# A change to a kernel

A Trainium2 kernel in raw Bass. Each change is traced through the code before it is run; then its result is given, and at the end why.

## The inputs

From the reference program:

~~~python
kernel_name = 'mk_lm_tower_d1_tok_ids4096_r4_4f096e'
~~~

The reference program's inputs, by name, type and shape:

~~~text
x: int32 [8, 512]
L0_tok_probs: float32 [8]
L0_tok_E_in: float32 [8, 50257, 32]
L0_tok_W_out: float32 [8, 1024, 32]
L0_attn_in_proj_w: float32 [1024, 4096]
L0_attn_conv_w: float32 [2048, 4]
L0_attn_conv_b: float32 [2048]
L0_attn_x_proj_w: float32 [96, 2048]
L0_attn_dt_proj_w: float32 [2048, 64]
L0_attn_dt_bias: float32 [2048]
L0_attn_A_log: float32 [2048, 16]
L0_attn_D_param: float32 [2048]
L0_attn_out_proj_w: float32 [1024, 2048]
L0_attn_dt_ln_w: float32 [64]
L0_attn_B_ln_w: float32 [16]
L0_attn_C_ln_w: float32 [16]
L0_ffn_W: float32 [1024, 1024]
L0_ffn_b: float32 [1024]
L0_ffn_A: float32 [64, 1024]
L0_ffn_B: float32 [1024, 64]
L0_ffn_gate_w: float32 [4, 1024]
L0_ffn_gate_b: float32 [4]
~~~

## The kernel

This version passes the check below. Parts that the changes do not touch are left out, as marked.

~~~python
from contextlib import ExitStack
import concourse.bass as bass
from concourse import mybir
ALU = mybir.AluOpType
ACT = mybir.ActivationFunctionType
AX = mybir.AxisListType
F32 = mybir.dt.float32
I32 = mybir.dt.int32
P = 128
TB = 4
GT = 4
HB = 2
# ... lines 13 to 15 left out
STEPS = 64
SLOTS = 4 * STEPS
# ... lines 18 to 27 left out
X_SLOT = {4 * (25 + c) + 3: c for c in range(16)}
XP_SLOT = {4 * (29 + 2 * q) + m: (q, m) for q in range(8) for m in range(4)}
BCT_SLOT = 4 * 47 + 3
Z_SLOT = {36: 4, 37: 5, 74: 6, 75: 7, 78: 8, 79: 9, 83: 10, 84: 11, 198: 12, 199: 13, 202: 14, 203: 15,
# ... lines 32 to 40 stand in the diff
A_RS = {4 * (h + 21) + 2: tp for tp, h in HALVES}
A_FL = {4 * (h + 23) + 2: tp for tp, h in HALVES}
# ... lines 43 to 50 stand in the diff
V_S = {4 * h + (42, 80)[half]: (tp, half) for tp, h in HALVES for half in range(2)}
V_M = {4 * (h + 20) + 1: tp for tp, h in HALVES}
V_SC = {4 * (h + 23) + 3: tp for tp, h in HALVES}
V_CH = {4 * (h + 24) + 3: tp for tp, h in HALVES}
V_ADD = {4 * h + (109, 126)[half]: (tp, half) for tp, h in HALVES for half in range(2)}
V_CONV = A_TAP
V_SUM = {slot + 7: gi for slot, gi in D_SLOT.items()}
V_E2, V_NORM, A_NORM, V_SCALE = 16, 4 * 45, 4 * 45 + 2, 4 * 47
P_E2, P_NORM = V_E2 + 5, A_NORM + 4
P_RS = {slot + 4: tp for slot, tp in A_RS.items()}
# ... lines 61 to 68 left out
def by_vector(S, tb):
    return tb < TB - 1 or S % 16 == 15
def ge(eng, sem, value):
    if value <= 0:
        return
    eng.wait_ge(sem, value)
class It:
    def __init__(self, b, nb):
        self.b = b
        self.nb = nb
        self.scan = 0 <= b < nb
        self.behind = 1 <= b <= nb
# ... lines 81 to 90 stand in the diff
            rows += [(slot, bank, (kind, b + 1)) for kind, slot in (("E1", E1_SLOT), ("E3", E3_SLOT)) for bank in "mx"]
            rows += [(E2_SLOT[2 * k], bank, ("E2", b + 1)) for k, bank in enumerate("mx")]
            rows += [(slot, "m", ("X", b + 1, c)) for slot, c in X_SLOT.items()]
            rows += [(min(XP_SLOT), "x", ("XP", b + 1)), (BCT_SLOT, "m", ("B", b + 1))]
# ... lines 95 to 106 stand in the diff
def orders(nb):
# ... lines 108 to 116 stand in the diff
            place[kind, batch, tile] = len(place)
    emptied, dt_before, last = {"m": {}, "x": {}}, {"m": {}, "x": {}}, {"m": None, "x": None}
    count = {"m": 0, "x": 0}
    for banks, key in rows:
        for bank in banks:
            emptied[bank][key] = count[bank]
            if last[bank] is not None and last[bank][0] == "D":
                dt_before[bank][key] = GT * last[bank][1] + last[bank][2] + 1
            last[bank] = key
            if key[0] != "D":
                count[bank] += 1
# ... lines 128 to 131 left out
def build(nc, ids, ein, wout, probs_col, w_in, conv_w, conv_b, wx, dtw, dt_bias, a_log, d_par, ln_w,
          w_o, w_f, ag, bt, gate_b, out):
    NB, L, H = out.shape
    DT = conv_w.shape[1]
    KH = H // P
    R = dtw.shape[0]
    N = a_log.shape[2]
    E = wx.shape[2]
    LR = bt.shape[0] - 1
    NR = ag.shape[2] - LR
    LC = LR + NR
    LH = L // 2
    RANK = 2 * P
    GROUPS = DT // GT
# ... lines 146 to 153 left out
    m_fill, x_fill, m_after_dt, x_after_dt, ring = orders(NB)
    by_place = {place: key for key, place in ring.items()}
    with ExitStack() as ctx:
# ... lines 157 to 160 left out
        def sem(name):
            return ctx.enter_context(nc.semaphore(name))
# ... lines 163 to 190 left out
        cz = sb("cz", [P, 2, 2, L])
        z_st = sb("z_st", [P, 2, 2, L])
# ... lines 193 to 197 left out
        ident = sb("ident", [P, P])
        ones_sb = sb("ones_sb", [P, P])
        zero_sb = sp_tmp[:, 0, 0:P]
        cw_sb = sb("cw_sb", [P, DT, 4])
        cb_sb = sb("cb_sb", [P, DT])
        dtb_sb = sb("dtb_sb", [P, DT])
# ... lines 204 to 229 left out
        hT_ps = psum("hT_ps", [P, 2, L])
        f_ps = psum("f_ps", [P, HB, L])
        m_ps = psum("m_ps", [P, L])
        x_ps = psum("x_ps", [P, L])
        x_bank = (dA_ps[:, 0, :], dA_ps[:, 1, :], hT_ps[:, 0, :], hT_ps[:, 1, :])
        w_loaded = [sem(f"w_loaded{j}") for j in range(4)]
        y_loaded = [sem(f"y_loaded{j}") for j in range(4)]
        m_loaded = [sem(f"m_loaded{j}") for j in range(4)]
        m_stored = [sem(f"m_stored{j}") for j in range(4)]
        chunk_loaded = [sem(f"chunk_loaded{j}") for j in range(3)]
# ... lines 240 to 245 stand in the diff
        xcg_loaded, szg_loaded, dtw_loaded, idx_loaded, lowb_loaded, wf_loaded, bt_loaded = (
            sem(n) for n in ("xcg_loaded", "szg_loaded", "dtw_loaded", "idx_loaded", "lowb_loaded", "wf_loaded", "bt_loaded"))
        low_stored, out_stored, b_stored, bias_stored, consts, consts_w = (
            sem(n) for n in ("low_stored", "out_stored", "b_stored", "bias_stored", "consts", "consts_w"))
        hT_ready, back_mm, dt_mm, o_step, emb_mm, f_step, l3_mm, fl_mm, rt_mm, f_mm, e1_mm, e2_mm, e3_mm, x_mm, z_mm, xp_mm, bct_mm = (
            sem(n) for n in ("hT_ready", "back_mm", "dt_mm", "o_step", "emb_mm", "f_step", "l3_mm", "fl_mm", "rt_mm", "f_mm",
                             "e1_mm", "e2_mm", "e3_mm", "x_mm", "z_mm", "xp_mm", "bct_mm"))
        wt_mm, g_mm, chunk_mm, sums_mm, ag_mm, ag_done, bias_mm, bias_copied = (
            sem(n) for n in ("wt_mm", "g_mm", "chunk_mm", "sums_mm", "ag_mm", "ag_done", "bias_mm", "bias_copied"))
        m_free, x_free, f_free, p_free = sem("m_free"), sem("x_free"), sem("f_free"), sem("p_free")
        scan_done, stt_done, part_scaled, part_added, gate_done, routed, shifted, bc_done, c_copied, dt_done = (
            sem(n) for n in ("scan_done", "stt_done", "part_scaled", "part_added", "gate_done", "routed", "shifted", "bc_done",
                             "c_copied", "dt_done"))
        var1_done, mv2_done, rms_done, rstd1_done, rstd2_done, rrms_done, root_chain, rrms_chain, rstd1_near, rstd2_near, rrms_near, newton = (
            sem(n) for n in ("var1_done", "mv2_done", "rms_done", "rstd1_done", "rstd2_done", "rrms_done", "root_chain", "rrms_chain", "rstd1_near", "rstd2_near",
                             "rrms_near", "newton"))
        dev_done = sem("dev_done")
        e_chain, l_chain, conv_chain, sh_chain, rt_chain, bc_chain = (
            sem(n) for n in ("e_chain", "l_chain", "conv_chain", "sh_chain", "rt_chain", "bc_chain"))
        setup_v, setup_a, setup_p, wp_chain, wpc_ready, g_ready = (
            sem(n) for n in ("setup_v", "setup_a", "setup_p", "wp_chain", "wpc_ready", "g_ready"))
        exp_done, low_scaled, tap_done, silu_done, zsilu_done, sp_chain, sp_done, exp_scores, sums_copied, wt_evac, st_evac = (
            sem(n) for n in ("exp_done", "low_scaled", "tap_done", "silu_done", "zsilu_done", "sp_chain", "sp_done",
                             "exp_scores", "sums_copied", "wt_evac", "st_evac"))
        mul_done, dtu_done, yg_done = (sem(n) for n in ("mul_done", "dtu_done", "yg_done"))
# ... lines 271 to 276 stand in the diff
                    step(It(b, NB), s)
        @block.sync
        def _(sp):
            def load_w(bb, pos, src):
                j, prev = pos % 4, pos - 4
                if prev < 0 and bb == 0:
                    sp.wait_ge(sums_mm, 2)
                elif prev % 24 < 16:
                    ge(sp, o_step, 32 * bb + 16 * (prev // 24) + prev % 24 + 1)
                else:
                    ge(sp, f_step, 16 * bb + 8 * (prev // 24) + prev % 24 - 16 + 1)
                sp.dma_start(w_ring[:, j, :], src).then_inc(w_loaded[j], 16)
# ... lines 289 to 295 left out
            def load_m(kind, batch, tile):
                place = ring[kind, batch, tile]
                j = place % 4
                if place >= 4:
                    kind_before, batch_before, tile_before = by_place[place - 4]
                    sp.wait_ge(x_mm if kind_before == "X" else z_mm, 16 * batch_before + tile_before + 1)
                if batch == 0 and tile % 4 == 0:
                    for part in (2 * (tile // 4), 2 * (tile // 4) + 1):
                        part += 0 if kind == "X" else 8
                        sp.wait_ge(m_stored[part % 4], 16 * (part // 4 + 1))
                sp.dma_start(m_ring[:, j, :], m_dram[tile if kind == "X" else 16 + tile]).then_inc(m_loaded[j], 16)
            def load_chunk(c, after):
                ge(sp, chunk_mm, after)
                sp.dma_start(chunks[chunk_at[c]][:, :, :], w_in[4 * c:4 * c + 4].rearrange("e p d -> p e d")) \
                    .then_inc(chunk_loaded[chunk_at[c]], 16)
            def load_dtw(gn):
                ge(sp, dt_mm, 4 * gn)
                gi = gn % GROUPS
                sp.dma_start(dtw_sb[0:R, :], dtw[:, gi * L:(gi + 1) * L]).then_inc(dtw_loaded, 16)
# ... lines 315 to 322 stand in the diff
            def load_szg(b, g, pair):
                sp.wait_ge(z_stored[pair], 16 * (4 * b + g + 1))
                sp.dma_start(szg[:, :, :], sz_dram[b:b + 1, 4 * g + 2 * pair:4 * g + 2 * pair + 2, :, :]
                              .rearrange("o i p t -> p (o i) t")).then_inc(szg_loaded, 16)
            def load_idx(bn):
                for tb in range(TB):
                    ge(sp, low_loaded[tb], 16 * bn)
# ... lines 330 to 335 stand in the diff
                        if kp >= 0:
                            load_w(bb, 24 * tp + 8 * half + kp, w_o[8 * half + kp])
                            load_y(bb, tp, half, kp)
                        elif half == 0:
                            ge(sp, emb_mm, 4 * bb + 2 * tp)
                            sp.wait_ge(low_stored, 16 * (bb + 1))
                            sp.dma_start(lowTb[:, :, :, :].rearrange("p b k t -> p (b k t)"),
                                         low_dram[bb, :, tp * L:(tp + 1) * L]).then_inc(lowb_loaded, 16)
                    if it.behind and slot in W_SLOT and W_SLOT[slot][3] == 0:
                        tp, half, k, m = W_SLOT[slot]
# ... lines 346 to 353 stand in the diff
                        half = SUMS_SLOT[slot][0]
                        if half:
                            sp.wait_ge(sums_mm, 1)
                        else:
                            sp.wait_ge(chunk_mm, 16)
                        sp.dma_start(w_ring[:, :, :], w_f[4 * half:4 * half + 4].rearrange("k p c -> p k c")).then_inc(wf_loaded, 16)
# ... lines 360 to 378 left out
                if n == 2 and (it.scan if g else it.scan_before):
                    gp, by = (g - 1) % GROUPS, it.b if g else it.b - 1
                    sp.wait_ge(yg_done, 4 * (G - 1) + 2)
                    sp.nop(nofuse=True)
                    load_szg(by, gp, 1)
            for dst, src in ((wout_sb, wout), (pc_sb, probs_col)):
                sp.dma_start(dst[:], src).then_inc(consts_w, 16)
            load_idx(0)
            for c in range(3):
                load_chunk(c, 0)
            for dst, src in ((a_sb[:], a_log), (cw_sb[:], conv_w), (cb_sb[:], conv_b), (dtb_sb[:], dt_bias), (d_sb[:], d_par),
                             (lnw_sb[:, 0:R], ln_w[:, 0:R]), (lnw_sb[:, R + 1:E + 1], ln_w[:, R:E]), (gb_sb[:], gate_b),
                             (wx_sb[:], wx), (ag_sb[:], ag), (bt_sb[0:LR, :], bt[0:LR, :])):
                sp.dma_start(dst, src).then_inc(consts, 16)
            load_idx(1)
            load_chunk(3, 2)
# ... lines 395 to 408 stand in the diff
            nc.gpsimd.memset(zero_sb, 0.0).then_inc(setup_p, 1)
            pool.wait_ge(setup_p, 1)
            nc.gpsimd.affine_select(out=ident[:, :], in_=zero_sb, compare_op=ALU.not_equal, fill=1.0, base=0,
# ... lines 412 to 459 left out
            def second_root(bb, tp):
                at = 2 * bb + tp
                pool.wait_ge(rstd2_near, at + 1)
# ... lines 463 to 465 left out
                pool.wait_ge(rstd2_done, at + 1)
# ... lines 467 to 518 left out
        def _(pe):
            def weights_turned():
# ... lines 521 to 523 left out
                for q, bank in enumerate(banks):
                    for hk in (2 * q, 2 * q + 1):
                        for k in range(2):
                            mm = nc.tensor.transpose(bank[:, ((hk % 2) * 2 + k) * P:((hk % 2) * 2 + k + 1) * P],
                                                     wpc[:, k, hk * P:(hk + 1) * P], ident[:, :])
                    mm.then_inc(wt_mm, 1)
            def gram():
                pe.wait_ge(wt_evac, 4)
                for k in range(2):
                    for hk in range(KH):
                        mm = nc.tensor.matmul(m_ps[:, k * RANK:(k + 1) * RANK], wpcT[:, hk, k * P:(k + 1) * P], wpcT[:, hk, :],
# ... lines 535 to 541 left out
            def x_empty(key):
                if key in x_after_dt:
                    pe.wait_ge(dt_done, x_after_dt[key])
                else:
                    ge(pe, x_free, x_fill[key])
            def dense_sums(half, m):
# ... lines 548 to 551 left out
                mm = nc.tensor.matmul(f_ps[:, half, :], ones_sb[:, :], w_ring[:, m // 2, (m % 2) * L:(m % 2 + 1) * L],
# ... lines 553 to 555 left out
            def score_sums():
                pe.wait_ge(sums_copied, 1)
                for k in range(KH):
                    mm = nc.tensor.matmul(f_ps[:, 0, 0:LC], ones_sb[:, :], ag_sb[:, k, :], start=(k == 0), stop=(k == KH - 1))
                mm.then_inc(ag_mm, 1)
            def fold_rows(c, k, hk):
# ... lines 562 to 565 left out
                mm = nc.tensor.matmul(f_ps[:, k, :].rearrange("p (e d) -> p e d", e=4), wpcT[:, hk, k * P:(k + 1) * P],
# ... lines 567 to 569 left out
            def states_transposed(it, s, tb):
# ... lines 571 to 581 left out
                for i in range(GT):
                    mm = nc.tensor.transpose(hT_ps[:, tb % 2, i * P:(i + 1) * P],
                                             h_sb[:, s % 2, i, tb * P:(tb + 1) * P], ident[:, :])
                mm.then_inc(hT_ready, 1)
            def y_back(it, s, half):
                G = GROUPS * it.b + s // 16
                for i in (2 * half, 2 * half + 1):
# ... lines 589 to 592 left out
                    for tb in range(TB):
                        mm = nc.tensor.transpose(hT_ps[:, i % 2, tb * P:(tb + 1) * P], y_acc[:, tb, i * P:(i + 1) * P],
                                                 ident[:, :])
                    mm.then_inc(back_mm, 1)
            def dt_raw(gn, g, i):
# ... lines 598 to 603 left out
                bank = x_ps if dt_in_x(g, i) else m_ps
                nc.tensor.matmul(bank[:, :], dtw_sb[:, i * P:(i + 1) * P], dtB[0:R + 1, :], start=True, stop=True) \
                    .then_inc(dt_mm, 1)
            def out_rows(bb, tp, half, kp, m):
                i, tb = m // 2, m % 2
                if kp < 0:
# ... lines 610 to 616 left out
                    mm = nc.tensor.matmul(f_ps[:, tb, :], lowTb[:, tb, i, :], wout_sb[:, i, half * L:(half + 1) * L],
# ... lines 618 to 627 left out
                mm = nc.tensor.matmul(f_ps[:, tb, :], y_ring[:, j, i, tb * P:(tb + 1) * P],
# ... lines 629 to 631 left out
            def rows_turned(bb, tp, j):
                tb = j // 2
                pe.wait_ge(f_free, f_fill(bb, tp, F_T + max(j - 1, 0)))
                for k in range(4):
                    hk = 4 * (j % 2) + k
                    mm = nc.tensor.transpose(f_ps[:, j % 2, k * P:(k + 1) * P], res[:, tb, hk * P:(hk + 1) * P], ident[:, :])
                mm.then_inc(l3_mm, 1)
            def rank_scores(bb, tp, m):
# ... lines 640 to 643 left out
                for k in range(4 * (m % 2), 4 * (m % 2) + 4):
                    mm = nc.tensor.matmul(x_ps[:, tb * LC:(tb + 1) * LC], h2nT[:, k, tb * P:(tb + 1) * P],
# ... lines 646 to 648 left out
            def dense_rows(bb, tp, half, k, m):
# ... lines 650 to 656 left out
                mm = nc.tensor.matmul(f_ps[:, tb, :], h2nT[:, 2 * k + i, tb * P:(tb + 1) * P],
                                      w_ring[:, j, i * L:(i + 1) * L], start=(k == 0 and i == 0), stop=False)
                if m == 3:
                    mm.then_inc(f_step, 1)
            def mask_turned(bb, tp):
# ... lines 662 to 664 left out
                for tb in range(HB):
                    mm = nc.tensor.transpose(m_ps[0:LR + 2, tb * P:(tb + 1) * P], xm[:, tb, :], ident[:, :])
                mm.then_inc(rt_mm, 1)
            def low_rank_rows(bb, tp, half):
                if half == 0:
                    pe.wait_ge(m_free, m_fill["T", bb, tp] + 1)
                    if bb == 0 and tp == 0:
                        pe.wait_ge(bt_loaded, 16)
                for tb in range(HB):
                    mm = nc.tensor.matmul(f_ps[:, tb, :], xmT[:, tb * P:(tb + 1) * P], bt_sb[:, half * L:(half + 1) * L],
                                          start=False, stop=True)
                mm.then_inc(f_mm, 1)
            def low_turned(ba, kind, ready):
                m_empty((kind, ba))
                x_empty((kind, ba))
                for tb in range(TB):
                    bank = m_ps if tb < 2 else x_ps
                    for k in range(2):
                        mm = nc.tensor.transpose(bank[:, ((tb % 2) * 2 + k) * P:((tb % 2) * 2 + k + 1) * P],
                                                 low[:, tb, k * P:(k + 1) * P], ident[:, :])
                mm.then_inc(ready, 1)
# ... lines 686 to 689 left out
            def low_normed(ba):
                pe.wait_ge(low_scaled, ba + 1)
                low_turned(ba, "E3", e3_mm)
            def low_gram(ba, tb):
# ... lines 694 to 696 left out
                bank = m_ps if tb < 2 else x_ps
                for k in range(2):
                    mm = nc.tensor.matmul(bank[:, (tb % 2) * RANK:(tb % 2 + 1) * RANK], lowT[:, ba % 2, tb, k, :], g_sb[:, k, :],
                                          start=(k == 0), stop=(k == 1))
                if tb == TB - 1:
                    mm.then_inc(e2_mm, 1)
            def in_rows(kind, batch, tile, bank, done):
                place = ring[kind, batch, tile]
                j = place % 4
                pe.wait_ge(m_loaded[j], 16 * (place // 4 + 1))
                for k in range(2):
                    mm = nc.tensor.matmul(bank, m_ring[:, j, k * P:(k + 1) * P], lowT[:, batch % 2, :, k, :],
                                          start=(k == 0), stop=(k == 1))
                mm.then_inc(done, 1)
# ... lines 711 to 713 left out
            def z_rows(bz, tile):
                if tile % 2:
                    x_empty(("Z", bz, tile))
                    in_rows("Z", bz, tile, x_ps[:, :], z_mm)
                else:
                    m_empty(("Z", bz, tile))
                    in_rows("Z", bz, tile, m_ps[:, :], z_mm)
            def xp_rows(ba, q, tb):
                if tb == 0:
                    pe.wait_ge(silu_done, 8 * ba + q + 1)
# ... lines 724 to 730 stand in the diff
                    mm.then_inc(xp_mm, 1)
            def bc_turned(ba):
                pe.wait_ge(bc_done, ba + 1)
                m_empty(("B", ba))
                for k in range(TB):
                    mm = nc.tensor.transpose(m_ps[0:R + 1 + N, k * P:(k + 1) * P], bcn[:, k, 0:R + 1 + N], ident[:, :])
                mm.then_inc(bct_mm, 1)
            def fill(it, slot):
# ... lines 739 to 759 left out
                if it.ahead:
# ... lines 761 to 764 left out
                    if slot == E3_SLOT:
                        low_normed(ba)
                    if slot in XP_SLOT:
                        xp_rows(ba, *XP_SLOT[slot])
                    if slot in X_SLOT:
# ... lines 770 to 777 stand in the diff
                        dt_raw(GROUPS * it.b + g + 1, g, i)
            def step(it, s):
                back = s % 16 == 0 and (it.scan if s else it.scan_before)
# ... lines 781 to 784 left out
                for tb in range(TB):
                    if it.scan:
                        states_transposed(it, s, tb)
                    if not back:
                        fill(it, 4 * s + tb)
                    elif tb in (1, 2):
                        fill(it, 4 * s + tb + 1)
# ... lines 792 to 797 stand in the diff
            fold(0, 1)
            pe.wait_ge(g_ready, 1)
            low_plain(0)
            fold(1, 0)
            for tb in range(TB):
# ... lines 803 to 835 stand in the diff
            def linked(chain, at, ins):
                ins.then_inc(chain, 1)
                dve.wait_ge(chain, at)
            def accumulate(S, tb):
                n = S % 16
                dve.wait_ge(hT_ready, 4 * S + tb + 1)
                if n == 0:
                    nc.vector.tensor_scalar(y_acc[:, tb, :], hT_ps[:, tb % 2, :], c_now[:, tb, n:n + 1], None, ALU.mult) \
# ... lines 844 to 852 left out
            def gate(it, s, i):
# ... lines 854 to 858 left out
                nc.vector.scalar_tensor_tensor(out=xcg[:, i, :], in0=xcg[:, i, :], scalar=d_sb[:, 4 * gp + i:4 * gp + i + 1],
                                               in1=hT_ps[:, i % 2, :], op0=ALU.mult, op1=ALU.add).then_inc(gate_done, 1)
            def softplus_sum(gn, g, i):
                bank = x_ps if dt_in_x(g, i) else m_ps
# ... lines 863 to 886 left out
            def add_rows(bb, tp, half):
                dve.wait_ge(f_mm, 4 * bb + 2 * tp + half + 1)
                for tb in range(HB):
                    ins = nc.vector.scalar_tensor_tensor(out=res[:, tb, half * L:(half + 1) * L], in0=f_ps[:, tb, :],
                                                         scalar=rstd2[:, tb:tb + 1], in1=res[:, tb, half * L:(half + 1) * L],
                                                         op0=ALU.mult, op1=ALU.add)
# ... lines 893 to 899 stand in the diff
                        out=row[:, j:L], in0=bank[:, 0:L - j], scalar=cw_sb[:, c, 3 - j:4 - j], in1=row[:, j:L],
                        op0=ALU.mult, op1=ALU.add))
                nc.vector.scalar_tensor_tensor(out=row[:, 3:L], in0=bank[:, 0:L - 3], scalar=cw_sb[:, c, 0:1], in1=row[:, 3:L],
                                               op0=ALU.mult, op1=ALU.add).then_inc(done, 1)
            def scores(bb, tp):
                base = 3 * (2 * bb + tp)
                dve.wait_ge(x_free, x_fill["FL", bb, tp] + 1)
# ... lines 907 to 915 left out
            def choose(bb, tp):
# ... lines 917 to 919 left out
                at = [base]
# ... lines 921 to 941 left out
            def project_squares(ba):
                x = x_ps[:, 0:TB * E].rearrange("p (b c) -> p b c", b=TB)
                dve.wait_ge(xp_mm, 8 * ba + 8)
                ge(dve, c_copied, ba)
                nc.vector.tensor_copy(bcn[:, :, 0:R], x[:, :, 0:R]).then_inc(bc_chain, 1)
                nc.vector.tensor_copy(bcn[:, :, R + 1:E + 1], x[:, :, R:E]).then_inc(x_free, 1)
                dve.wait_ge(bc_chain, 3 * ba + 1)
                dve.wait_ge(x_free, x_fill["XP", ba] + 1)
# ... lines 950 to 1023 left out
            dve.wait_ge(consts, 16 * NCONST)
# ... lines 1025 to 1034 left out
        def _(act):
# ... lines 1036 to 1044 left out
            def fold_stored(c, k):
                at = 2 * c + k
                j = at % 4
                act.wait_ge(chunk_mm, at + 1)
                ge(act, m_stored[j], 16 * (at // 4))
                nc.scalar.activation(folded[:, j, :], f_ps[:, k, :], ACT.Copy).then_inc(st_evac, 1)
                act.wait_ge(st_evac, at + 1)
                act.dma_start(m_dram[4 * c:4 * c + 4, :, k * P:(k + 1) * P].rearrange("e p d -> p e d"),
                              folded[:, j, :].rearrange("p (e d) -> p e d", e=4)).then_inc(m_stored[j], 16)
            def softplus_parts(gn, g, i):
                bank, tmp, base = x_ps if dt_in_x(g, i) else m_ps, sp_tmp[:, i % 2, :], 2 * (4 * gn + i)
                act.wait_ge(dt_mm, 4 * gn + i + 1)
                ge(act, dt_done, 4 * gn + i - 1)
                nc.scalar.activation(tmp, bank[:, :], ACT.Abs).then_inc(sp_chain, 1)
                act.wait_ge(sp_chain, base + 1)
                nc.scalar.activation(tmp, tmp, ACT.Exp, scale=-1.0).then_inc(sp_chain, 1)
                act.wait_ge(sp_chain, base + 2)
                nc.scalar.activation(tmp, tmp, ACT.Ln, bias=1.0).then_inc(sp_done, 1)
# ... lines 1063 to 1073 left out
                ge(act, mul_done, 4 * (S - 3))
                act.dma_start(b_row[:, j, :], b_dram[b:b + 1, 0, n * L:(n + 1) * L].to_broadcast([P, L])) \
                    .then_inc(b_loaded[j], 16)
# ... lines 1077 to 1098 stand in the diff
            def z_silu(bz, q):
                act.wait_ge(m_free, m_fill["Z", bz, 2 * q] + 1)
                act.wait_ge(x_free, x_fill["Z", bz, 2 * q + 1] + 1)
                nc.scalar.activation(z_st[:, q % 2, :, :], z_st[:, q % 2, :, :], ACT.Silu).then_inc(zsilu_done, 1)
                nc.scalar.preload_act_table_set(EXP_LN_SET)
                act.wait_ge(zsilu_done, 8 * bz + q + 1)
                act.dma_start(sz_dram[bz:bz + 1, 2 * q:2 * q + 2, :, :].rearrange("o i p t -> p (o i) t"),
                              z_st[:, q % 2, :, :]).then_inc(z_stored[q % 2], 16)
            def scale_part(S):
                tb, b, n = TB - 1, S // STEPS, S % 16
# ... lines 1109 to 1114 left out
                nc.scalar.activation(y_acc[:, tb, :] if n == 0 else y_part[:, :], hT_ps[:, tb % 2, :], ACT.Copy,
                                     scale=c_now[:, tb, n:n + 1]).then_inc(part_scaled, 1)
            def low_copied(ba, half):
                if half == 0:
                    act.wait_ge(e1_mm, ba + 1)
                    ge(act, z_mm, 16 * (ba - 1))
                    nc.scalar.activation(lowT[:, ba % 2, 0:2, :, :], m_ps[:, :].rearrange("p (b k t) -> p b k t", b=2, k=2),
                                         ACT.Copy).then_inc(m_free, 1)
                    return
                nc.scalar.activation(lowT[:, ba % 2, 2:4, :, :], x_ps[:, :].rearrange("p (b k t) -> p b k t", b=2, k=2),
                                     ACT.Copy).then_inc(x_free, 1)
                act.wait_ge(m_free, m_fill["E1", ba] + 1)
                act.wait_ge(x_free, x_fill["E1", ba] + 1)
                act.dma_start(low_dram[ba], lowT[:, ba % 2, :, :, :].rearrange("p b k t -> p (b k t)")).then_inc(low_stored, 16)
            def low_roots(ba):
                act.wait_ge(m_free, m_fill["E2", ba] + 1)
                act.wait_ge(x_free, x_fill["E2", ba] + 1)
# ... lines 1132 to 1134 left out
                nc.scalar.activation(rstd1[:, :], rstd1[:, :], ACT.Exp, scale=-0.5).then_inc(rstd1_near, 1)
# ... lines 1136 to 1142 left out
            def normed_copied(ba, half):
                if half == 0:
                    act.wait_ge(e3_mm, ba + 1)
                    act.wait_ge(low_stored, 16 * (ba + 1))
                    nc.scalar.activation(lowT[:, ba % 2, 0:2, :, :], m_ps[:, :].rearrange("p (b k t) -> p b k t", b=2, k=2),
                                         ACT.Copy).then_inc(m_free, 1)
                    return
                nc.scalar.activation(lowT[:, ba % 2, 2:4, :, :], x_ps[:, :].rearrange("p (b k t) -> p b k t", b=2, k=2),
                                     ACT.Copy).then_inc(x_free, 1)
            def bc_copied(ba):
                act.wait_ge(bct_mm, ba + 1)
                ge(act, b_stored, 16 * ba)
                nc.scalar.activation(dtB[:, :], m_ps[0:R + 1 + N, :], ACT.Copy).then_inc(m_free, 1)
                act.wait_ge(m_free, m_fill["B", ba] + 1)
# ... lines 1157 to 1163 left out
            def rows_scale(bb, tp):
                at = 2 * bb + tp
# ... lines 1166 to 1172 left out
            def project_roots(ba):
                act.wait_ge(rms_done, ba + 1)
                nc.scalar.activation(rms[:, 0, :], rms_sum[:, 0, :], ACT.Ln, scale=1.0 / R, bias=eps_sb[:, 1:2])
                nc.scalar.activation(rms[:, 1:3, :], rms_sum[:, 1:3, :], ACT.Ln, scale=1.0 / N, bias=eps_sb[:, 1:2]).then_inc(rrms_chain, 1)
                act.wait_ge(rrms_chain, ba + 1)
                nc.scalar.activation(rms[:, :, :], rms[:, :, :], ACT.Exp, scale=-0.5).then_inc(rrms_near, 1)
# ... lines 1179 to 1188 left out
            def scores_copied(bb, tp):
                act.wait_ge(fl_mm, 2 * bb + tp + 1)
                ge(act, routed, 2 * bb + tp)
                nc.scalar.activation(fl_sb[:, :, :], x_ps[:, 0:HB * LC].rearrange("p (b c) -> p b c", b=HB),
                                     ACT.Copy).then_inc(x_free, 1)
            def beside(it, slot):
                bb, ba = it.b - 1, it.b + 1
                if it.behind:
# ... lines 1197 to 1207 left out
                    if slot in A_XM:
# ... lines 1209 to 1211 left out
                        nc.scalar.activation(xmT[:, :], m_ps[0:LR + 2, 0:LH], ACT.Copy).then_inc(m_free, 1)
# ... lines 1213 to 1217 left out
                if it.ahead:
# ... lines 1219 to 1228 left out
                    if slot in A_TAP:
                        tap(ba, A_TAP[slot], m_ps[:, :])
                    if slot in A_SILU:
                        q = A_SILU[slot]
                        act.wait_ge(m_free, m_fill["X", ba, 2 * q + 1] + 1)
                        conv_silu(ba, q)
                        nc.scalar.preload_act_table_set(EXP_LN_SET)
                        conv_stored(ba, q)
                    if slot == BCT_SLOT + 6:
                        bc_copied(ba)
# ... lines 1239 to 1253 stand in the diff
                        softplus_parts(GROUPS * it.b + g + 1, g, i)
                if it.b == 0 and slot - 6 in SUMS_SLOT and SUMS_SLOT[slot - 6][1] == KH - 1:
                    sums_kept(SUMS_SLOT[slot - 6][0])
            def step(it, s):
                S, g, n = STEPS * it.b + s, s // 16, s % 16
                G = GROUPS * it.b + g
                for i in range(GT):
                    if i == 1 and 0 <= S - 2 < NB * STEPS and not by_vector(S - 2, TB - 1):
                        scale_part(S - 2)
                    if it.scan:
# ... lines 1264 to 1266 left out
                        if S == 0 and i < 2:
                            act.wait_ge(p_free, 16)
                        nc.scalar.activation(dA_ps[:, i % 2, :], dt_sb[:, g % 2, i, :], ACT.Exp,
                                             scale=a_sb[:, 4 * g + i, n:n + 1]).then_inc(exp_done, 1)
                    beside(it, 4 * s + i)
                if s + 2 < STEPS:
                    if it.scan:
                        b_broadcast(it.b, s + 2)
                elif it.ahead:
                    b_broadcast(it.b + 1, s + 2 - STEPS)
                if n in (2, 4) and (it.scan if g else it.scan_before):
                    gp, p = (g - 1) % GROUPS, n // 2 - 1
                    by = it.b if g else it.b - 1
                    act.wait_ge(yg_done, 4 * (G - 1) + 2 * p + 2)
# ... lines 1281 to 1286 stand in the diff
            low_copied(0, 0)
            low_copied(0, 1)
# ... lines 1289 to 1333 stand in the diff
    import numpy as _np
    import concourse.bacc as _bacc
    from concourse import mybir as _mybir
    from concourse.bass_utils import run_bass_kernel_spmd as _run
    a = {k: _np.asarray(v) for k, v in inputs.items()}
# ... lines 1339 to 1368 left out
~~~

## The check

Each version is built for the chip and then run in the instruction-level simulator with its race detector on. The run must end, and the outputs must be finite and agree with the reference within bounds. A version can fail by a data race, a semaphore race, a deadlock, NaN or inf, wrong values, a read of memory that it has not written, or a refusal by the build. The simulator fills memory that was never written with NaN and refuses most reads of bytes that still belong to an earlier tile.

## Change 1, to the kernel above

~~~diff
--- before.py
+++ after.py
@@ -32,9 +32,11 @@
           248: 0, 249: 1, 252: 2, 253: 3}
 D_AT = ((28, 29, 33, 34), (93, 97, 101, 105), (166, 170, 174, 178), (214, 215, 218, 219))
 D_SLOT = {slot: (g, i) for g in range(4) for i, slot in enumerate(D_AT[g])}
-FOLD_SLOT = {24 * (c - 5) + m: (c, m) for c in (5, 6, 7) for m in range(16)}
-SUMS_SLOT = {72 + 16 * half + m: (half, m) for half in range(2) for m in range(8)}
-AG_SLOT = 104
+Z_FIRST = {36: 0, 37: 1, 40: 2, 41: 3, 66: 4, 67: 5}
+FOLD_AT = {4: 2, 5: 38, 6: 62, 7: 86}
+FOLD_SLOT = {at + m: (c, m) for c, at in FOLD_AT.items() for m in range(16)}
+SUMS_SLOT = {106 + 16 * half + m: (half, m) for half in range(2) for m in range(8)}
+AG_SLOT = 138
 GATHER_AT = 40
 A_O = {4 * h + (40, 78)[half]: (tp, half) for tp, h in HALVES for half in range(2)}
 A_T = {slot + 6: tpj for slot, tpj in T_SLOT.items()}
@@ -43,8 +45,8 @@
 A_EXP = {4 * (h + 24) + 1: tp for tp, h in HALVES}
 A_XM = {4 * (h + 25) + 3: tp for tp, h in HALVES}
 A_OUT = {4 * (h + 32): tp for tp, h in HALVES}
-A_Z = {(slot + 6) % SLOTS: tile for slot, tile in Z_SLOT.items()}
 A_ZS = {3: 0, 67: 1, 78: 2, 82: 3, 99: 4, 131: 5, 223: 6, 233: 7}
+A_ZS_FIRST = {48: 0, 54: 1, 78: 2, 82: 3, 99: 4, 131: 5, 223: 6, 233: 7}
 A_TAP = {4 * (27 + c) + 1: c for c in range(16)}
 A_SILU = {4 * (29 + 2 * q) + 2: q for q in range(8)}
 A_SP = {slot + 5: gi for slot, gi in D_SLOT.items()}
@@ -81,10 +83,14 @@
         self.ahead = b < nb - 1
         self.scan_before = 1 <= b <= nb
         self.ahead2 = b + 2 < nb
-    def z_batch(self, tile):
-        return self.b if tile >= 4 else self.b + 1
-    def z_here(self, tile):
-        return self.scan if tile >= 4 else self.ahead
+    def z_tiles(self):
+        own = {slot: (self.b, tile) for slot, tile in Z_SLOT.items() if tile >= 4} if self.scan else {}
+        if self.b == 0:
+            own = {slot: (b, tile) for slot, (b, tile) in own.items() if tile >= 6}
+            own.update({slot: (0, tile) for slot, tile in Z_FIRST.items()})
+        if self.ahead:
+            own.update({slot: (self.b + 1, tile) for slot, tile in Z_SLOT.items() if tile < 4})
+        return own
     def fills(self):
         b, rows = self.b, []
         if self.ahead:
@@ -95,12 +101,12 @@
         if self.behind:
             rows += [(slot, "m", ("T", b - 1, tp)) for slot, tp in RT_SLOT.items()]
             rows += [(slot, "x", ("FL", b - 1, tp)) for slot, (tp, m) in FL_SLOT.items() if m == 0]
-        rows += [(slot, "mx"[tile % 2], ("Z", self.z_batch(tile), tile)) for slot, tile in Z_SLOT.items() if self.z_here(tile)]
+        rows += [(slot, "mx"[tile % 2], ("Z", bz, tile)) for slot, (bz, tile) in self.z_tiles().items()]
         rows += [(slot, "mx"[dt_in_x(g, i)], ("D", 4 * b + g + 1, i)) for slot, (g, i) in D_SLOT.items()
                  if (self.scan if g < 3 else self.ahead)]
         return sorted(rows)
     def tiles(self):
-        rows = [(slot, "Z", self.z_batch(tile), tile) for slot, tile in Z_SLOT.items() if self.z_here(tile)]
+        rows = [(slot, "Z", bz, tile) for slot, (bz, tile) in self.z_tiles().items()]
         if self.ahead:
             rows += [(slot, "X", self.b + 1, c) for slot, c in X_SLOT.items()]
         return sorted(rows)
@@ -108,9 +114,7 @@
     rows = [("mx", (kind, 0)) for kind in ("E1", "E2", "E3")]
     rows += [("x", ("XP", 0)), ("m", ("B", 0))]
     rows += [("mx"[dt_in_x(3, i)], ("D", 0, i)) for i in range(GT)]
-    rows += [("mx"[tile % 2], ("Z", 0, tile)) for tile in range(4)]
     place = {("X", 0, c): c for c in range(16)}
-    place.update({("Z", 0, tile): 16 + tile for tile in range(4)})
     for b in range(nb + 1):
         rows += [(bank, key) for slot, bank, key in It(b, nb).fills()]
         for slot, kind, batch, tile in It(b, nb).tiles():
@@ -240,6 +244,7 @@
         y_stored = [sem(f"y_stored{j}") for j in range(2)]
         b_loaded = [sem(f"b_loaded{j}") for j in range(4)]
         u_loaded = [sem(f"u_loaded{j}") for j in range(2)]
+        first_stored = [sem(f"first_stored{j}") for j in range(4)]
         cz_stored = [sem(f"cz_stored{j}") for j in range(2)]
         z_stored = [sem(f"z_stored{j}") for j in range(2)]
         low_loaded = [sem(f"low_loaded{j}") for j in range(TB)]
@@ -271,6 +276,8 @@
         NCONST = 11
         before_first = It(-1, NB)
         block = ctx.enter_context(nc.Block())
+        def pair_at(ba, q):
+            return z_st[:, q % 2, :, :] if ba == 0 and q % 4 >= 2 else cz[:, q % 2, :, :]
         def run(step):
             for b in range(NB + 1):
                 for s in range(STEPS):
@@ -315,8 +322,11 @@
                 sp.dma_start(dtw_sb[R:R + 1, :], bias_dram[:, gi * L:(gi + 1) * L]).then_inc(dtw_loaded, 16)
             def load_u(gn, gi, bn):
                 ge(sp, mul_done, 64 * (gn - 1))
-                for j in range(2):
-                    sp.wait_ge(cz_stored[j], 16 * (4 * bn + gi + 1))
+                for q in (2 * gi, 2 * gi + 1):
+                    if bn == 0:
+                        sp.wait_ge(first_stored[q % 4], 16 * (q // 4 + 1))
+                    else:
+                        sp.wait_ge(cz_stored[q % 2], 16 * (4 * (bn - 1) + gi + 1))
                 sp.nop(nofuse=True)
                 sp.dma_start(u_sb[:, gi % 2, :, :], xc_dram[bn:bn + 1, 4 * gi:4 * gi + 4, :, :]
                               .rearrange("o i p t -> p (o i) t")).then_inc(u_loaded[gi % 2], 16)
@@ -330,6 +340,7 @@
                 sp.dma_start(idx[:, :], ids[bn]).then_inc(idx_loaded, 16)
             def step(it, s):
                 bb = it.b - 1
+                z_tiles = it.z_tiles()
                 for slot in range(4 * s, 4 * s + 4):
                     if it.behind and slot in O_SLOT and O_SLOT[slot][3] == 0:
                         tp, half, kp, m = O_SLOT[slot]
@@ -346,8 +357,8 @@
                         load_w(bb, 24 * tp + 16 + 4 * half + k, w_f[4 * half + k])
                     if it.ahead and slot in X_SLOT:
                         load_m("X", it.b + 1, X_SLOT[slot])
-                    if slot in Z_SLOT and it.z_here(Z_SLOT[slot]):
-                        load_m("Z", it.z_batch(Z_SLOT[slot]), Z_SLOT[slot])
+                    if slot in z_tiles:
+                        load_m("Z", *z_tiles[slot])
                     if it.b == 0 and slot in FOLD_SLOT and FOLD_SLOT[slot][1] == 15 and FOLD_SLOT[slot][0] < 7:
                         load_chunk(FOLD_SLOT[slot][0] + 1, 2 * FOLD_SLOT[slot][0] + 2)
                     if it.b == 0 and slot in SUMS_SLOT and SUMS_SLOT[slot][1] == 0:
@@ -395,14 +406,13 @@
             for c in range(4):
                 load_m("X", 0, c)
             load_chunk(4, 6)
-            for c in range(4, 16):
+            for c in range(4, 8):
                 load_m("X", 0, c)
             sp.wait_ge(bias_stored, 16)
             load_dtw(0)
+            for c in range(8, 16):
+                load_m("X", 0, c)
             load_u(0, 0, 0)
-            for tile in range(4):
-                load_m("Z", 0, tile)
-            load_chunk(5, 10)
             run(step)
         @block.gpsimd
         def _(pool):
@@ -724,7 +734,7 @@
                     if q == 0:
                         x_empty(("XP", ba))
                 for c in (2 * q, 2 * q + 1):
-                    mm = nc.tensor.matmul(x_ps[:, tb * E:(tb + 1) * E], cz[:, q % 2, c % 2, tb * P:(tb + 1) * P],
+                    mm = nc.tensor.matmul(x_ps[:, tb * E:(tb + 1) * E], pair_at(ba, q)[:, c % 2, tb * P:(tb + 1) * P],
                                           wx_sb[:, c, :], start=(c == 0 and tb == 0), stop=(c == 15),
                                           skip_group_check=True)
                 if tb == TB - 1:
@@ -770,8 +780,9 @@
                         x_rows(ba, X_SLOT[slot])
                     if slot == BCT_SLOT:
                         bc_turned(ba)
-                if slot in Z_SLOT and it.z_here(Z_SLOT[slot]):
-                    z_rows(it.z_batch(Z_SLOT[slot]), Z_SLOT[slot])
+                z_tiles = it.z_tiles()
+                if slot in z_tiles:
+                    z_rows(*z_tiles[slot])
                 if slot in D_SLOT:
                     g, i = D_SLOT[slot]
                     if it.scan if g < 3 else it.ahead:
@@ -792,6 +803,13 @@
             def fold(c, k):
                 for hk in range(KH):
                     fold_rows(c, k, hk)
+            def x_pair(q):
+                for c in (2 * q, 2 * q + 1):
+                    ge(pe, p_free, c - 3)
+                    in_rows("X", 0, c, x_bank[c % 4], x_mm)
+            def xp_pair(q):
+                for tb in range(TB):
+                    xp_rows(0, q, tb)
             weights_turned()
             gram()
             fold(0, 0)
@@ -803,33 +821,33 @@
                 low_gram(0, tb)
             fold(1, 1)
             fold(2, 0)
+            low_normed(0)
+            pe.wait_ge(consts, 16 * NCONST)
+            x_empty(("XP", 0))
+            nc.tensor.transpose(hT_ps[0:DT, 1, 0:P], dtb_sb[:, :], ident[:, :]).then_inc(bias_mm, 1)
+            x_pair(0)
+            pe.wait_ge(bias_copied, 1)
+            x_pair(1)
             fold(2, 1)
-            low_normed(0)
+            x_pair(2)
+            xp_pair(0)
             fold(3, 0)
+            x_pair(3)
+            xp_pair(1)
             fold(3, 1)
-            pe.wait_ge(m_free, 3)
-            pe.wait_ge(x_free, x_fill["XP", 0])
-            pe.wait_ge(consts, 16 * NCONST)
-            nc.tensor.transpose(hT_ps[0:DT, 1, 0:P], dtb_sb[:, :], ident[:, :]).then_inc(bias_mm, 1)
-            for c in range(16):
-                if c == 3:
-                    pe.wait_ge(bias_copied, 1)
-                if c % 2 == 0 and c >= 4:
-                    for tb in range(TB):
-                        xp_rows(0, c // 2 - 2, tb)
-                ge(pe, p_free, c - 3)
-                in_rows("X", 0, c, x_bank[c % 4], x_mm)
-            for tb in range(TB):
-                xp_rows(0, 6, tb)
-            fold(4, 0)
-            for tb in range(TB):
-                xp_rows(0, 7, tb)
-            fold(4, 1)
+            x_pair(4)
+            xp_pair(2)
+            x_pair(5)
+            xp_pair(3)
+            x_pair(6)
+            xp_pair(4)
+            x_pair(7)
+            xp_pair(5)
+            xp_pair(6)
+            xp_pair(7)
             bc_turned(0)
             for i in range(GT):
                 dt_raw(0, 3, i)
-            for tile in range(4):
-                z_rows(0, tile)
             run(step)
         @block.vector
         def _(dve):
@@ -893,7 +911,7 @@
                 ins.then_inc(f_free, 1)
             def conv(ba, c, bank, done):
                 base = 2 * (16 * ba + c)
-                row = cz[:, (c // 2) % 2, c % 2, :]
+                row = pair_at(ba, c // 2)[:, c % 2, :]
                 dve.wait_ge(tap_done, 16 * ba + c + 1)
                 for j in (1, 2):
                     linked(conv_chain, base + j, nc.vector.scalar_tensor_tensor(
@@ -1077,22 +1095,29 @@
             def tap(ba, c, bank):
                 q = c // 2
                 act.wait_ge(x_mm, 16 * ba + c + 1)
-                if c % 2 == 0:
-                    ge(act, cz_stored[q % 2], 16 * (4 * ba + q // 2))
-                    ge(act, xp_mm, 8 * ba + q - 1)
-                nc.scalar.activation(cz[:, q % 2, c % 2, :], bank, ACT.Identity, scale=cw_sb[:, c, 3:4],
+                if c % 2 == 0 and ba:
+                    ge(act, cz_stored[q % 2], 16 * (4 * (ba - 1) + q // 2))
+                    act.wait_ge(xp_mm, 8 * ba + q - 1)
+                elif c % 2 == 0 and q >= 4:
+                    act.wait_ge(first_stored[q % 4], 16 * (q // 4))
+                    act.wait_ge(xp_mm, q - 3)
+                nc.scalar.activation(pair_at(ba, q)[:, c % 2, :], bank, ACT.Identity, scale=cw_sb[:, c, 3:4],
                                      bias=cb_sb[:, c:c + 1]).then_inc(tap_done, 1)
             def conv_silu(ba, q):
-                nc.scalar.activation(cz[:, q % 2, :, :], cz[:, q % 2, :, :], ACT.Silu).then_inc(silu_done, 1)
+                pair = pair_at(ba, q)
+                nc.scalar.activation(pair, pair, ACT.Silu).then_inc(silu_done, 1)
             def conv_stored(ba, q):
                 act.wait_ge(silu_done, 8 * ba + q + 1)
                 act.dma_start(xc_dram[ba:ba + 1, 2 * q:2 * q + 2, :, :].rearrange("o i p t -> p (o i) t"),
-                              cz[:, q % 2, :, :]).then_inc(cz_stored[q % 2], 16)
+                              pair_at(ba, q)).then_inc(cz_stored[q % 2] if ba else first_stored[q % 4], 16)
             def z_copied(bz, tile):
                 q = tile // 2
                 act.wait_ge(z_mm, 16 * bz + tile + 1)
                 if tile % 2 == 0:
                     ge(act, z_stored[q % 2], 16 * (4 * bz + q // 2))
+                    if bz == 0 and q < 2:
+                        act.wait_ge(first_stored[2 + q], 16 * 2)
+                        act.wait_ge(xp_mm, 8)
                     nc.scalar.activation(z_st[:, q % 2, 0, :], m_ps[:, :], ACT.Copy).then_inc(m_free, 1)
                 else:
                     nc.scalar.activation(z_st[:, q % 2, 1, :], x_ps[:, :], ACT.Copy).then_inc(x_free, 1)
@@ -1239,15 +1264,14 @@
                 if it.b == 0 and slot - 6 in FOLD_SLOT and FOLD_SLOT[slot - 6][1] % 8 == 7:
                     c, m = FOLD_SLOT[slot - 6]
                     fold_stored(c, m // 8)
-                if slot in A_Z:
-                    tile = A_Z[slot]
-                    bz = it.b if tile >= 4 or slot < 8 else it.b + 1
-                    if bz < NB and (bz or tile >= 4):
-                        z_copied(bz, tile)
-                if slot in A_ZS:
-                    q = A_ZS[slot]
-                    if it.scan and (it.b or q >= 2):
-                        z_silu(it.b, q)
+                z_tiles, z_late = it.z_tiles(), It(it.b - 1, NB).z_tiles() if it.b else {}
+                if slot - 6 in z_tiles:
+                    z_copied(*z_tiles[slot - 6])
+                if slot - 6 + SLOTS in z_late:
+                    z_copied(*z_late[slot - 6 + SLOTS])
+                z_silus = A_ZS if it.b else A_ZS_FIRST
+                if slot in z_silus and it.scan:
+                    z_silu(it.b, z_silus[slot])
                 if slot in A_SP:
                     g, i = A_SP[slot]
                     if it.scan if g < 3 else it.ahead:
@@ -1281,6 +1305,13 @@
                     act.dma_start(y_dram[by:by + 1, 4 * gp + 2 * p:4 * gp + 2 * p + 2, :, :]
                                   .rearrange("o i p t -> p (o i) t"), xcg[:, 2 * p:2 * p + 2, :]) \
                         .then_inc(y_stored[p], 16)
+            def taps(q):
+                for c in (2 * q, 2 * q + 1):
+                    tap(0, c, x_bank[c % 4])
+            def silu_stored(q):
+                act.wait_ge(p_free, 2 * q + 2)
+                conv_silu(0, q)
+                conv_stored(0, q)
             weights_turned()
             fold_stored(0, 0)
             fold_stored(0, 1)
@@ -1289,45 +1320,47 @@
             act.wait_ge(setup_p, 8)
             act.wait_ge(consts, 16 * NCONST)
             nc.scalar.activation(a_sb[:], a_sb[:], ACT.Exp).then_inc(setup_a, 1)
-            for c, k in ((1, 0), (1, 1), (2, 0)):
-                fold_stored(c, k)
+            fold_stored(1, 0)
             low_roots(0)
-            fold_stored(2, 1)
             low_times(0, 0)
             low_times(0, 1)
+            fold_stored(1, 1)
+            fold_stored(2, 0)
             normed_copied(0, 0)
             normed_copied(0, 1)
-            fold_stored(3, 0)
-            fold_stored(3, 1)
             act.wait_ge(bias_mm, 1)
             nc.scalar.activation(dtB[0:DT, 0:P], hT_ps[0:DT, 1, 0:P], ACT.Copy).then_inc(bias_copied, 1)
             act.wait_ge(bias_copied, 1)
             act.dma_start(bias_dram[0, :].rearrange("(c p) -> c p", p=P), dtB[0:DT, 0:P]).then_inc(bias_stored, 16)
-            for q in range(8):
-                for c in (2 * q, 2 * q + 1):
-                    tap(0, c, x_bank[c % 4])
-                if q:
-                    act.wait_ge(p_free, 2 * q)
-                    conv_silu(0, q - 1)
-                    conv_stored(0, q - 1)
-            act.wait_ge(p_free, 16)
-            conv_silu(0, 7)
-            conv_stored(0, 7)
+            taps(0)
+            taps(1)
+            silu_stored(0)
+            fold_stored(2, 1)
+            taps(2)
+            silu_stored(1)
+            fold_stored(3, 0)
+            taps(3)
+            silu_stored(2)
+            fold_stored(3, 1)
+            taps(4)
+            silu_stored(3)
+            taps(5)
+            silu_stored(4)
+            taps(6)
+            silu_stored(5)
+            taps(7)
+            silu_stored(6)
+            silu_stored(7)
             nc.scalar.preload_act_table_set(EXP_LN_SET)
-            fold_stored(4, 0)
-            fold_stored(4, 1)
             act.wait_ge(setup_v, 1)
             project_roots(0)
             act.wait_ge(bias_stored, 16)
             bc_copied(0)
-            for i in range(GT):
-                softplus_parts(0, 3, i)
+            softplus_parts(0, 3, 0)
             b_broadcast(0, 0)
             b_broadcast(0, 1)
-            for q in range(2):
-                z_copied(0, 2 * q)
-                z_copied(0, 2 * q + 1)
-                z_silu(0, q)
+            for i in range(1, GT):
+                softplus_parts(0, 3, i)
             run(step)
             act.wait_ge(out_stored, 16 * 2 * NB)
 def kernel(**inputs):
~~~

### Trace

1. Hunks in order.
 - Tables: `Z_FIRST`, `FOLD_AT` (chunks 4..7 at slots 2, 38, 62, 86), `SUMS_SLOT` from 106, `AG_SLOT` 138, `A_ZS_FIRST`; `A_Z` is dropped.
 - `z_tiles()` replaces `z_batch`/`z_here`; `fills`, `tiles` and `orders` follow it.
 - New semaphores `first_stored[0..3]`; `pair_at` puts batch 0 pairs 2, 3, 6, 7 in `z_st`.
 - `load_u` waits on `first_stored` for batch 0. SP prologue: X loads 8..15 follow `load_dtw(0)`; the Z loads and `load_chunk(5, 10)` leave.
 - PE prologue interleaves folds, `x_pair` and `xp_pair`; `fold(4,*)` and Z tiles 0..3 move into the loop.
 - DVE `conv` uses `pair_at`.
 - ACT: new waits in `tap` and `z_copied`; the prologue is reordered; Z copies follow `z_tiles`.

2. Z order. At b=0, tiles sit at 36:0, 37:1, 40:2, 41:3, 66:4, 67:5, 74:6, 75:7, 78:8 up to 203:15, then batch 1 tiles 0..3 at 248..253. `z_mm` thus still counts 16*bz+tile+1 in order. `fills()`, `tiles()` and the PE all use the same dictionary, so `m_fill`, `x_fill` and `ring` describe what PE does. At b=1 tiles 4..15 return to `Z_SLOT`. ACT copies at slot+6: 252 and 253 land at slots 2 and 3 of the next trip through `z_late`, 248 and 249 at 254 and 255. At b=NB `z_late` is empty. The counts hold.

3. Does the prologue stop? PE runs fold(2,0), then `low_normed(0)`, which needs `low_times` on ACT; these now precede `fold_stored(1,1)`, and nothing there waits on a later PE fold. `fold_stored(2,0)` needs `chunk_mm` 5, reached before `low_normed`. `x_empty(("XP", 0))` opens after `normed_copied(0, 1)`, and `bias_mm` then lets ACT through. `x_pair(1)` follows `bias_copied`, so hT bank 1 (c=3) is written after ACT's read.

4. The removed `pe.wait_ge(m_free, 3)`: X rows read all of lowT, whose first half was signalled by `m_free`. The x copy comes later on ACT. The Trainium skill's PSUM page calls the ScalarE queue strict FIFO, and `project_roots` in the passing code makes a last activation's increment stand for an earlier write. The `x_free` wait therefore covers both halves.

5. SP against PE. `load_chunk(4, 6)` blocks SP until fold(2,1), which needs only X 0..3, already issued. X4 waits for parts 2 and 3 (`m_stored[2]`, `[3]` >= 16), stored by ACT before the taps. X8 waits for parts 4 and 5 at 32; `fold_stored(2,1)` follows `silu_stored(0)`. X12 waits for parts 6 and 7; `fold_stored(3,1)` follows `silu_stored(2)`, and PE fold(3,1) precedes `x_pair(4)`. `bias_stored` is met before any of X8's conditions matter. No cycle.

6. Pair reuse in batch 0. Tap q=4 waits `first_stored[0]` >= 16 and `xp_mm` >= 1; `xp_pair(0)` precedes `x_pair(4)`. q=5 needs 2, q=6 needs 3, q=7 needs 4, and `xp_pair(3)` precedes `x_pair(6)`. PE `xp_pair(3)` needs `silu_done` 4, issued after taps(4). `xp_pair(4)` needs 5, after taps(5). Banks: `ge(pe, p_free, c - 3)` keeps conv c-4 ahead of X c. Each `first_stored[j]` second increment is issued only after the wait for the first, so its thresholds are unambiguous.

7. `z_st` handover. `z_copied(0, 0)` waits `first_stored[2]` >= 32 and `xp_mm` >= 8; tile 2 waits `first_stored[3]` >= 32. Those are exactly the stores of pairs 6 and 7 and every XP read. The later store of `z_st[0]` is guarded by `z_stored[0]` >= 16 at tile 4.

8. Batch 1 pair 0: `ge(act, cz_stored[0], 0)` vanishes, leaving `xp_mm` >= 7. That covers PE's read of batch 0 pair 4 in cz[0], but not the DMA read signalled by `first_stored[0]` = 32. Is tap(1,0) at slot 109 ordered after it? `load_u` with gi=2 waits `first_stored[0]` and `[1]` >= 32 on SP. If it is issued in group 1 before slot 103, SP's later `load_m("X", 1, 0)` carries that order through `m_loaded`, PE and `x_mm` to the tap. Its guard `mul_done` 64*(2-1) fits group 1; the issuing line is left out. Pairs 2 and above wait on batch 1's own `cz_stored`. No printed line breaks the chain.

9. Loop folds. Chunk 4 (slots 2..17) is stored at ACT slots 15 and 23; Z0 at SP slot 36 waits for `m_stored[0]`, `[1]` >= 48. Chunk 5 is stored at 51 and 59, before Z4 at 66. Chunk 6 occupies 62..77, stored at 75 and 83, but Z8 is at slot 78 and waits for part 13, `m_stored[1]` >= 64. PE can thus stand at 78 until ACT reaches 83.

10. Is that a cycle? At 78 PE has given `chunk_mm` 14 (slot 77) and the transposes of S=19 for tb 0..2. ACT slots 79..83 copy tiles 6 and 7 (PE slots 74, 75), run `z_silu` for tiles 4..7, scale S=18's last part and compute S=20's exponentials. Tile 8's copy is at 84, after 83. Scans of S=20 reuse `h_sb[0]`, last read at S=18. No visible line needs slot 78. SP, held at 78, owes step 20 nothing printed. It is a stall that ends.

11. Back steps. At s=16 and 32 `fill` in the printed loop covers only 4s+2 and 4s+3, while FOLD now uses 64, 65 and SUMS uses 128, 129. Would those matmuls be skipped, giving wrong values? Four lines between `back` and the loop are left out. `y_back` takes a `half`, and the shifted call `4 * s + tb + 1` leaves exactly two slots for that place. The skip cannot be concluded from printed lines.

12. SUMS. SP loads w_f at slot 106 after `chunk_mm` 16 (PE slot 101), the second half after `sums_mm` 1 (PE slot 113, before 122). f_ps[1]'s last fold is copied at ACT slot 107, before PE 122. `load_w` at b=1 still waits `sums_mm` 2. The waits in `dense_sums` are left out.

13. Operands: `z_st` and `cz` share shape and dtype, so every `pair_at` operand stays legal; SBUF does not grow. Moving `b_broadcast` between `softplus_parts` calls changes no count.

14. Weighing: no fault follows from printed lines. The riskiest new access is tap(1,0) over cz[0], closed by `sp.wait_ge(first_stored[q % 4], 16 * (q // 4 + 1))` and SP's later X load; next come the fold slots 64 and 65. The forecast is a pass, with doubt over those unseen lines.

Verdict before the run: it passes the check (chance of passing: 66 in 100).

### Result

The version passed the check. It also gave the right result on a Trainium2 chip.

## Why change 1 passed

A near version deadlocked:

~~~text
DeadlockException: Deadlock detected!
simulate(): machine quiescent with 30 timeline(s) still parked — deadlock:
  core 0 I-10358: parked on SemWait { wait: SyncWait { sync_type: semaphore, id: 181, ant_name: Some("scan_done"), wait_mode: sem_ge_imm, wait_value: Some(4), wait_reg: None }, receive_overhead_ns: 29 }
  core 0 I-129: parked on SemWait { wait: SyncWait { sync_type: semaphore, id: 171, ant_name: Some("chunk_mm"), wait_mode: sem_ge_imm, wait_value: Some(10), wait_reg: None }, receive_overhead_ns: 0 }
[cut]
~~~

From that version to this one:

~~~diff
--- before.py
+++ after.py
@@ -1265,5 +1265,5 @@
                     c, m = FOLD_SLOT[slot - 6]
                     fold_stored(c, m // 8)
-                z_tiles, z_late = it.z_tiles(), It(it.b - 1, NB).z_tiles()
+                z_tiles, z_late = it.z_tiles(), It(it.b - 1, NB).z_tiles() if it.b else {}
                 if slot - 6 in z_tiles:
                     z_copied(*z_tiles[slot - 6])
~~~

The easy break was the late Z copy on the first trip. `A_Z` becomes `slot - 6 + SLOTS in z_late`, and `z_late` comes from the batch before.

At `it.b` = 0 that is `It(-1, NB)`. Its `ahead` is true, so its `z_tiles()` returns tiles 0..3 of batch 0 at 248, 249, 252 and 253. The guard `if it.b else {}` discards them. `Z_FIRST` now places those tiles at slots 36, 37, 40 and 41.

Without the guard, ACT slot 2 gives 2 - 6 + 256 = 252 and calls `z_copied(0, 2)`, which waits for `z_mm` >= 3. PE raises `z_mm` to 3 only at slot 40. ACT runs `beside` for slot 2 before the exponential with i = 3, so the fourth `exp_done` never comes and `scan_done` cannot reach 4. That fits the message's wait on `scan_done` 4, likely PE's at the first transposes.

The `chunk_mm` 10 wait matches `load_chunk(5, 10)`, issued by SP at fold slot 17; PE never gets there. ACT's own wait is in the cut part.

The rule comes from the code: a wait placed ahead of the work that its own signal depends on closes a cycle.

The trace in hindsight. The forecast was right, but no step tested `z_late` at b=0, where the near version stopped. Step 2 decided the slot map and followed the late copies only into later trips. Its "At b=NB `z_late` is empty" is false: `It(NB - 1, NB)` still scans and, with NB of 2 or more, holds tiles 4..15 at slots 36, 37 and 74..203 of its table; lookups start at 250, so none matches.

Step 10 is also wrong that ACT slots 79..83 run `z_silu` for tiles 4..7: `A_ZS_FIRST` has pair 2 (tiles 4 and 5) at slot 78, and only pair 3 (tiles 6 and 7), at 82, falls in that range; its conclusion does not change.

The other counts recompute: `chunk_mm` 5 and 14, `m_stored[1]` 64, `first_stored` 32, slots 103 and 109.

Steps 8, 11 and 12 rested on left-out lines. The pass settles in the simulator the order before tap(1,0), the fold slots 64 and 65, and the `dense_sums` waits. The right chip result agrees.

To carry over. When a loop's schedule looks back at the previous trip's table, evaluate that table for the trip before the first, and check whether work moved out of the prologue still appears in it.
